# First full version of a fused ViT block: patch embedding, causal attention and a top-2 mixture of experts on five hand-synchronised engines

A Trainium2 kernel in raw Bass, reviewed for correctness before it was run.

## The reference

~~~python
import numpy as np
import jax
import jax.numpy as jnp
def _softmax(x, axis=-1):
    return jax.nn.softmax(x, axis=axis)
def _gelu(x):
    return jax.nn.gelu(x, approximate=True)
def _silu(x):
    return jax.nn.silu(x)
def _sigmoid(x):
    return jax.nn.sigmoid(x)
def _layernorm(x, axis=-1, eps=1e-05):
    m = jnp.mean(x, axis=axis, keepdims=True)
    v = jnp.var(x, axis=axis, keepdims=True)
    return (x - m) / jnp.sqrt(v + eps)
def _scatter_add(tgt, idx, src, axis=0):
    return tgt.at[idx].add(src)
def _segment_sum(src, seg, n):
    return jax.ops.segment_sum(src, seg, n)
kernel_name = 'mk_vit_tower_d1_tok_img768_r4_859951'
def setup_inputs(seed: int=0):
    np.random.seed(seed)
    _w = jnp.asarray
    def _rec_inputs():
        import jax
        import jax.numpy as jnp
        _rk = jax.random.key(seed)
        x = -0.000222058 + 0.999998 * jax.random.normal(jax.random.fold_in(_rk, 1), (16, 3, 112, 112), jnp.float32)
        return x
    x = _rec_inputs()
    def _L0_tok_setup():
        import jax, jax.numpy as jnp
        import numpy as np
        from jax import lax
        HIDDEN = 192
        C_IN = 3
        PATCH = 16
        SIDE = 32
        NUM_PATCHES = SIDE * SIDE
        def _position_ids(nb_h, nb_w):
            boundaries = np.arange(1.0 / SIDE, 1.0, 1.0 / SIDE, dtype=np.float32)
            frac_h = np.arange(0.0, 1.0 - 1e-06, 1.0 / nb_h, dtype=np.float32)
            frac_w = np.arange(0.0, 1.0 - 1e-06, 1.0 / nb_w, dtype=np.float32)
            bh = np.searchsorted(boundaries, frac_h, side='right')
            bw = np.searchsorted(boundaries, frac_w, side='right')
            return jnp.asarray((bh[:, None] * SIDE + bw).reshape(-1), dtype=jnp.int32)
        key = jax.random.key(seed)
        k1, k2, k3 = jax.random.split(key, 3)
        pixel_values = jax.random.normal(k1, (32, C_IN, 128, 128), dtype=jnp.float32)
        conv_w = jax.random.normal(k2, (HIDDEN, C_IN, PATCH, PATCH), dtype=jnp.float32) * 0.02
        conv_b = jnp.zeros((HIDDEN,), dtype=jnp.float32)
        pos_table = jax.random.normal(k3, (NUM_PATCHES, HIDDEN), dtype=jnp.float32) * 0.02
        return {'pixel_values': pixel_values, 'conv_w': conv_w, 'conv_b': conv_b, 'pos_table': pos_table}
    _L0_tok_all = _L0_tok_setup()
    _L0_tok_in = {k: v for k, v in _L0_tok_all.items() if k in ('conv_w', 'conv_b', 'pos_table')}
    del _L0_tok_all
    def _L0_attn_setup():
        import jax, jax.numpy as jnp
        import numpy as np
        D_HEAD = 64
        IGNORE = -100000.0
        key = jax.random.key(seed)
        ks = jax.random.split(key, 5)
        B, S, D, H, M = (2, 512, 192, 12, D_HEAD)
        scale = 0.05
        return {'x': jax.random.normal(ks[0], (B, S, D), jnp.float32), 'W_Q': jax.random.normal(ks[1], (H, D, M), jnp.float32) * scale, 'b_Q': jnp.zeros((H, M), jnp.float32), 'W_K': jax.random.normal(ks[2], (H, D, M), jnp.float32) * scale, 'b_K': jnp.zeros((H, M), jnp.float32), 'W_V': jax.random.normal(ks[3], (H, D, M), jnp.float32) * scale, 'b_V': jnp.zeros((H, M), jnp.float32), 'W_O': jax.random.normal(ks[4], (H, M, D), jnp.float32) * scale, 'b_O': jnp.zeros((D,), jnp.float32)}
    _L0_attn_all = _L0_attn_setup()
    _L0_attn_in = {k: v for k, v in _L0_attn_all.items() if k in ('W_Q', 'b_Q', 'W_K', 'b_K', 'W_V', 'b_V', 'W_O', 'b_O')}
    del _L0_attn_all
    def _L0_ffn_setup():
        import jax, jax.numpy as jnp
        import numpy as np
        import math
        B, S, D = (4, 1024, 192)
        E = 8
        TOP_K = 2
        H = 512
        CAP_F = 1.25
        EPS = 1e-06
        ALPHA = 1.0
        key = jax.random.key(seed)
        k0, k1, k2, k3 = jax.random.split(key, 4)
        x = jax.random.normal(k0, (B, S, D), jnp.float32)
        gate_w = jax.random.normal(k1, (E, D), jnp.float32) * 0.02
        w13 = jax.random.normal(k2, (E, 2 * H, D), jnp.float32) * 0.02
        w2 = jax.random.normal(k3, (E, D, H), jnp.float32) * 0.02
        norm_w = jnp.ones((E, D), jnp.float32)
        return {'x': x, 'gate_w': gate_w, 'w13': w13, 'w2': w2, 'norm_w': norm_w}
    _L0_ffn_all = _L0_ffn_setup()
    _L0_ffn_in = {k: v for k, v in _L0_ffn_all.items() if k in ('gate_w', 'w13', 'w2', 'norm_w')}
    del _L0_ffn_all
    return {'x': x, 'L0_tok_conv_w': _L0_tok_in['conv_w'], 'L0_tok_conv_b': _L0_tok_in['conv_b'], 'L0_tok_pos_table': _L0_tok_in['pos_table'], 'L0_attn_W_Q': _L0_attn_in['W_Q'], 'L0_attn_b_Q': _L0_attn_in['b_Q'], 'L0_attn_W_K': _L0_attn_in['W_K'], 'L0_attn_b_K': _L0_attn_in['b_K'], 'L0_attn_W_V': _L0_attn_in['W_V'], 'L0_attn_b_V': _L0_attn_in['b_V'], 'L0_attn_W_O': _L0_attn_in['W_O'], 'L0_attn_b_O': _L0_attn_in['b_O'], 'L0_ffn_gate_w': _L0_ffn_in['gate_w'], 'L0_ffn_w13': _L0_ffn_in['w13'], 'L0_ffn_w2': _L0_ffn_in['w2'], 'L0_ffn_norm_w': _L0_ffn_in['norm_w']}
def reference(x, L0_tok_conv_w, L0_tok_conv_b, L0_tok_pos_table, L0_attn_W_Q, L0_attn_b_Q, L0_attn_W_K, L0_attn_b_K, L0_attn_W_V, L0_attn_b_V, L0_attn_W_O, L0_attn_b_O, L0_ffn_gate_w, L0_ffn_w13, L0_ffn_w2, L0_ffn_norm_w):
    import jax
    import jax.numpy as jnp
    def _L0_tok_ref(pixel_values, conv_w, conv_b, pos_table):
        import jax, jax.numpy as jnp
        import numpy as np
        from jax import lax
        HIDDEN = 192
        C_IN = 3
        PATCH = 16
        SIDE = 32
        NUM_PATCHES = SIDE * SIDE
        def _position_ids(nb_h, nb_w):
            boundaries = np.arange(1.0 / SIDE, 1.0, 1.0 / SIDE, dtype=np.float32)
            frac_h = np.arange(0.0, 1.0 - 1e-06, 1.0 / nb_h, dtype=np.float32)
            frac_w = np.arange(0.0, 1.0 - 1e-06, 1.0 / nb_w, dtype=np.float32)
            bh = np.searchsorted(boundaries, frac_h, side='right')
            bw = np.searchsorted(boundaries, frac_w, side='right')
            return jnp.asarray((bh[:, None] * SIDE + bw).reshape(-1), dtype=jnp.int32)
        B, _, H, W = pixel_values.shape
        nb_h, nb_w = (H // PATCH, W // PATCH)
        patches = lax.conv_general_dilated(pixel_values, conv_w, window_strides=(PATCH, PATCH), padding='VALID', dimension_numbers=('NCHW', 'OIHW', 'NCHW'))
        patches = patches + conv_b[None, :, None, None]
        embeddings = patches.reshape(B, HIDDEN, nb_h * nb_w).transpose(0, 2, 1)
        pos_ids = _position_ids(nb_h, nb_w)
        pos_emb = pos_table[pos_ids]
        return embeddings + pos_emb[None, :, :]
    def _L0_attn_ref(x, W_Q, b_Q, W_K, b_K, W_V, b_V, W_O, b_O):
        import jax, jax.numpy as jnp
        import numpy as np
        D_HEAD = 64
        IGNORE = -100000.0
        q = jnp.einsum('bqd,hdm->bqhm', x, W_Q) + b_Q
        k = jnp.einsum('bkd,hdm->bkhm', x, W_K) + b_K
        v = jnp.einsum('bkd,hdm->bkhm', x, W_V) + b_V
        scores = jnp.einsum('bqhm,bkhm->bhqk', q, k) / jnp.sqrt(jnp.asarray(D_HEAD, q.dtype))
        S = x.shape[1]
        causal = jnp.arange(S)[:, None] >= jnp.arange(S)[None, :]
        scores = jnp.where(causal[None, None, :, :], scores, jnp.asarray(IGNORE, scores.dtype))
        pattern = jax.nn.softmax(scores, axis=-1)
        z = jnp.einsum('bhqk,bkhm->bqhm', pattern, v)
        attn_out = jnp.einsum('bqhm,hmd->bqd', z, W_O) + b_O
        return attn_out
    def _L0_ffn_ref(x, gate_w, w13, w2, norm_w):
        import jax, jax.numpy as jnp
        import numpy as np
        import math
        B, S, D = (4, 1024, 192)
        E = 8
        TOP_K = 2
        H = 512
        CAP_F = 1.25
        EPS = 1e-06
        ALPHA = 1.0
        Bx, Sx, Dx = x.shape
        N = Bx * Sx
        cap = int(math.ceil(CAP_F * TOP_K * N / E))
        xf = x.reshape(N, Dx)
        logits = xf.astype(jnp.float32) @ gate_w.T
        probs = jax.nn.softmax(logits, axis=-1)
        top_p, top_i = jax.lax.top_k(probs, TOP_K)
        w = top_p / jnp.sum(top_p, axis=-1, keepdims=True)
        flat_e = top_i.reshape(-1)
        onehot = jax.nn.one_hot(flat_e, E, dtype=jnp.int32)
        pos = jnp.take_along_axis(jnp.cumsum(onehot, axis=0) - 1, flat_e[:, None], axis=1)[:, 0]
        keep = pos < cap
        didx = flat_e * cap + jnp.minimum(pos, cap - 1)
        safe = jnp.where(keep, didx, E * cap)
        x_rep = jnp.repeat(xf, TOP_K, axis=0)
        buf = jnp.zeros((E * cap + 1, Dx), x.dtype).at[safe].set(x_rep)
        buf = buf[:-1].reshape(E, cap, Dx)
        z = 2.0 * buf
        z = z * jax.lax.rsqrt(jnp.mean(z * z, axis=-1, keepdims=True) + EPS)
        z = z * norm_w[:, None, :]
        gu = jnp.einsum('ecd,ehd->ech', z, w13)
        g, u = jnp.split(gu, 2, axis=-1)
        y = buf + ALPHA * jnp.einsum('ech,edh->ecd', jax.nn.silu(g) * u, w2)
        y_tok = y.reshape(E * cap, Dx)[didx]
        cw = (w.reshape(-1) * keep.astype(w.dtype)).astype(x.dtype)
        out = (cw[:, None] * y_tok).reshape(N, TOP_K, Dx).sum(axis=1)
        return out.reshape(Bx, Sx, Dx)
    h = _L0_tok_ref(x, L0_tok_conv_w, L0_tok_conv_b, L0_tok_pos_table)
    h = h + _L0_attn_ref(_layernorm(h, axis=-1), L0_attn_W_Q, L0_attn_b_Q, L0_attn_W_K, L0_attn_b_K, L0_attn_W_V, L0_attn_b_V, L0_attn_W_O, L0_attn_b_O)
    h = h + _L0_ffn_ref(_layernorm(h, axis=-1), L0_ffn_gate_w, L0_ffn_w13, L0_ffn_w2, L0_ffn_norm_w)
    return h
_drawn_inputs = setup_inputs
def setup_inputs(seed=0):
    import zlib
    import numpy as np
    out = dict(_drawn_inputs(seed))
    spreads = {'L0_tok_conv_b': (0.0, 0.1),
     'L0_attn_b_Q': (0.0, 0.1),
     'L0_attn_b_K': (0.0, 0.8),
     'L0_attn_b_V': (0.0, 0.1),
     'L0_attn_b_O': (0.0, 0.1),
     'L0_ffn_norm_w': (1.0, 0.6)}
    factors = {'L0_ffn_w13': 6.888, 'L0_ffn_w2': 6.884}
    for name, (base, spread) in spreads.items():
        noise = np.random.default_rng([zlib.crc32(name.encode()), seed]).standard_normal(out[name].shape)
        drawn = base * np.exp(spread * noise) if base else spread * noise
        out[name] = jnp.asarray(drawn.astype(out[name].dtype))
    for name, factor in factors.items():
        out[name] = (out[name] * factor).astype(out[name].dtype)
    return out
~~~

## The kernel

A first version; none has passed the check yet.

The kernel runs the whole block in one launch. Image pairs go in two halves of four through convolution, layer norm, attention, residual and routing. Chosen rows are scattered into per-expert slots in DRAM. Eight experts then run two at a time with double-buffered weights and slots, and the results are gathered back and combined with the router shares. Every engine has its own instruction stream, and semaphores counted from the loop index let the stages of neighbouring pairs overlap without barriers.

~~~python
from contextlib import ExitStack
import numpy as np
import concourse.bass as bass
from concourse import mybir
IMAGES, CHANNELS, SIDE, PATCH = 16, 3, 112, 16
PER_SIDE = SIDE // PATCH
TOK = PER_SIDE * PER_SIDE
D = 192
HEADS, DH = 12, 64
HP = HEADS // 2
EXPERTS, TOPK, HID = 8, 2, 512
N = IMAGES * TOK
CAP = -(-5 * TOPK * N // (4 * EXPERTS))
GRID = 32
PT = 2 * TOK
PAIRS = IMAGES // 2
PH = 4
HALVES = PAIRS // PH
SLOT = 64
CK = D // 2
KC = CHANNELS * PATCH * PATCH // 128
STRIDE = 256
EROWS = (CAP + 1) // 2
EC = 2 * EROWS
JT = HID // 128
FAR = float(1 << 20)
LN_EPS, RMS_EPS = 1e-5, 1e-6
IGNORE = -100000.0
def vit_block(nc, patches, conv_w, conv_b, pos, w_q, w_k, w_v, w_o, b_q, b_k, b_v, b_o, gate, w13, w2,
              eye, causal, before, expert_no, out):
    f32, bf16, u32 = mybir.dt.float32, mybir.dt.bfloat16, mybir.dt.uint32
    ALU, ACT, AX = mybir.AluOpType, mybir.ActivationFunctionType, mybir.AxisListType
    slot_x = nc.dram_tensor("slot_x", [EXPERTS * STRIDE, D], f32, kind="Internal").ap()
    slot_y = nc.dram_tensor("slot_y", [EXPERTS * STRIDE, D], f32, kind="Internal").ap()
    with ExitStack() as ctx:
        def sb(name, shape, dt=f32):
            return ctx.enter_context(nc.sbuf_tensor(name, shape, dt))
        def sem(name):
            return ctx.enter_context(nc.semaphore(name))
        convw = sb("convw", [128, KC, D])
        posb = sb("posb", [PT, D])
        convb = sb("convb", [PT, D])
        wq = sb("wq", [CK, 2, HEADS * DH])
        wk = sb("wk", [CK, 2, HEADS * DH])
        wv = sb("wv", [CK, 2, HEADS * DH])
        wo = sb("wo", [128, HP, D])
        bq = sb("bq", [128, HP])
        bk = sb("bk", [128, HP])
        bv = sb("bv", [128, HP])
        bo = sb("bo", [PT, D])
        gatew = sb("gatew", [CK, 2, EXPERTS])
        ident = sb("ident", [128, 128])
        mask = sb("mask", [128, TOK])
        earlier = sb("earlier", [PT, PT], bf16)
        ones = sb("ones", [PT, PT], bf16)
        eno = sb("eno", [PT, TOPK, EXPERTS])
        mhalf = sb("mhalf", [PT, 1])
        zeros = sb("zeros", [128, EXPERTS * STRIDE * D // 512])
        xp = sb("xp", [128, PH, KC, PT])
        h = sb("h", [PT, PH, D])
        hb = sb("hb", [PT, PH, D])
        y = sb("y", [PT, 2, D])
        yT = sb("yT", [CK, 2, PH, 128])
        qT = sb("qT", [128, HP, PH, 2, SLOT])
        kB = sb("kB", [128, HP, PH, 2, 2, TOK])
        v = sb("v", [128, PH, HEADS * DH])
        stats = sb("stats", [PT, 2, 6])
        mv = sb("mv", [PT, 2, 2])
        ve = sb("ve", [PT, 2])
        rstd = sb("rstd", [PT, 2])
        sm = sb("sm", [128, 2, HEADS, TOK])
        sx = sb("sx", [128, 2, HEADS, TOK])
        prob = sb("prob", [128, 2, HEADS, SLOT])
        smax = sb("smax", [128, 2, HEADS])
        ssum = sb("ssum", [128, 2, HEADS])
        srec = sb("srec", [128, 2, HEADS])
        probT = sb("probT", [128, HEADS, 2, TOK])
        zT = sb("zT", [128, 2, HP, PT])
        h2 = sb("h2", [PT, PH, D])
        y2 = sb("y2", [PT, PH, D])
        y2T = sb("y2T", [CK, 2, PT])
        sq = sb("sq", [PT, D])
        ssq = sb("ssq", [PT, 2])
        msq = sb("msq", [PT, 2])
        rrms = sb("rrms", [PT, 2])
        stats2 = sb("stats2", [PT, 2, 6])
        mv2 = sb("mv2", [PT, 2, 2])
        ve2 = sb("ve2", [PT, 2])
        rstd2 = sb("rstd2", [PT, 2])
        zn = sb("zn", [PT, 2, D])
        lg = sb("lg", [PT, 2, EXPERTS])
        top = sb("top", [PT, 2, 8])
        topi = sb("topi", [PT, 2, 8], u32)
        chosen = sb("chosen", [PT, 2, TOPK])
        oneh = sb("oneh", [PT, 2, TOPK, EXPERTS])
        both = sb("both", [PT, 2, EXPERTS], bf16)
        seen = sb("seen", [PT, EXPERTS], bf16)
        gap = sb("gap", [PT, 2])
        ratio = sb("ratio", [PT, 2])
        picked = sb("picked", [PT, TOPK, EXPERTS])
        place = sb("place", [PT, TOPK])
        kept = sb("kept", [PT, TOPK])
        far = sb("far", [PT, TOPK])
        slotf = sb("slotf", [PT, TOPK])
        slotg = sb("slotg", [PT, TOPK])
        slot = sb("slot", [PT, 2, TOPK], u32)
        wsum = sb("wsum", [PT, 1])
        share = sb("share", [PT, TOPK])
        cw = sb("cw", [PT, TOPK])
        csum = sb("csum", [PT, 1])
        slot_all = sb("slot_all", [PT, PAIRS, TOPK], u32)
        cw_all = sb("cw_all", [PT, PAIRS, TOPK])
        base = sb("base", [PT, PAIRS, D])
        W13 = 2 * HID
        w13s = sb("w13s", [CK, 2, 2 * W13 + 2])
        w2s = sb("w2s", [128, 2, JT, D])
        xe = sb("xe", [128, 2, 2, D])
        zeT = sb("zeT", [CK, 2, 2, EC])
        sg = sb("sg", [128, 4, EC])
        hT = sb("hT", [128, 2, JT, EC])
        ye = sb("ye", [128, 2, 2, D])
        got = sb("got", [PT, PAIRS, TOPK, D])
        part = sb("part", [PT, 2, D])
        res = sb("res", [PT, PAIRS, D])
        ps = ctx.enter_context(nc.psum_tensor("ps", [128, 8, 512], f32))
        ld_conv, ld_qkv, ld_wo, ld_const, ld_gate = (sem(f"ld_{x}") for x in ("conv", "qkv", "wo", "const", "gate"))
        ld_x = [sem(f"ld_x{p}") for p in range(PH)]
        ld_w = [sem(f"ld_w{j}") for j in range(2)]
        ld_e = [sem(f"ld_e{j}") for j in range(2)]
        zeroed = sem("zeroed")
        posb_ready, sets, cleared = sem("posb_ready"), sem("sets"), sem("cleared")
        conv_done, yt_done, v_done, qk_done = (sem(x) for x in ("conv_done", "yt_done", "v_done", "qk_done"))
        s_done, pt_done, z_done, wo_done = (sem(x) for x in ("s_done", "pt_done", "z_done", "wo_done"))
        y2t_done, lg_done, before_done = (sem(x) for x in ("y2t_done", "lg_done", "before_done"))
        h_ready, mv_ready, rstd_ready, y_ready, hb_ready = (sem(x) for x in ("h_ready", "mv_ready", "rstd_ready", "y_ready", "hb_ready"))
        yT_ready, v_ready, q_ready, k_ready = (sem(x) for x in ("yT_ready", "v_ready", "q_ready", "k_ready"))
        sm_ready, sx_ready, exp_ready, p_ready = (sem(x) for x in ("sm_ready", "sx_ready", "exp_ready", "p_ready"))
        pta_ready, ptd_ready, z_ready = (sem(x) for x in ("pta_ready", "ptd_ready", "z_ready"))
        h2_ready, mv2_ready, rstd2_ready, y2_ready = (sem(x) for x in ("h2_ready", "mv2_ready", "rstd2_ready", "y2_ready"))
        y2T_ready, ssq_ready, rrms_ready, zn_ready = (sem(x) for x in ("y2T_ready", "ssq_ready", "rrms_ready", "zn_ready"))
        lg_ready, both_ready, gap_ready, ratio_ready = (sem(x) for x in ("lg_ready", "both_ready", "gap_ready", "ratio_ready"))
        before_read, slot_ready, seen_ready, base_ready = (sem(x) for x in ("before_read", "slot_ready", "seen_ready", "base_ready"))
        scattered = [[sem(f"scattered{a}{k}") for k in range(TOPK)] for a in range(2)]
        dve_seq, pool_seq = sem("dve_seq"), sem("pool_seq")
        held = sem("held")
        et_done, gu_done, down_done = sem("et_done"), sem("gu_done"), sem("down_done")
        zeT_ready, sg_ready, hT_ready, ye_ready = (sem(x) for x in ("zeT_ready", "sg_ready", "hT_ready", "ye_ready"))
        stored = [sem(f"stored{j}") for j in range(2)]
        gathered = [sem(f"gathered{t}") for t in range(PAIRS)]
        part_ready, res_ready, out_done = sem("part_ready"), sem("res_ready"), sem("out_done")
        CONST_LOADS = 11
        block = ctx.enter_context(nc.Block())
        @block.sync
        def _(sp):
            def load_x(p, pair):
                sp.dma_start(xp[:, p], patches[pair]).then_inc(ld_x[p], 16)
            def load_expert(j, e):
                sp.dma_start(w13s[:, j], w13[e]).then_inc(ld_w[j], 16)
                sp.dma_start(w2s[:, j], w2[e]).then_inc(ld_w[j], 16)
            def load_slots(j, e):
                sp.dma_start(xe[:, j], slot_x[bass.ds(e * STRIDE, STRIDE), :].rearrange("(p two) d -> p two d", two=2)).then_inc(ld_e[j], 16)
            def store_expert(j, e):
                sp.dma_start(slot_y[bass.ds(e * STRIDE, STRIDE), :].rearrange("(p two) d -> p two d", two=2), ye[:, j]).then_inc(stored[j], 16)
            sp.dma_start(convw[:], conv_w).then_inc(ld_conv, 16)
            load_x(0, 0)
            load_x(1, 1)
            load_x(2, 2)
            load_x(3, 3)
            sp.dma_start(wv[:], w_v).then_inc(ld_qkv, 16)
            sp.dma_start(wq[:], w_q).then_inc(ld_qkv, 16)
            sp.dma_start(wk[:], w_k).then_inc(ld_qkv, 16)
            sp.dma_start(wo[:], w_o).then_inc(ld_wo, 16)
            load_expert(0, 0)
            load_expert(1, 1)
            sp.wait_ge(cleared, 1)
            for q in range(4):
                sp.dma_start(slot_x.rearrange("(q p r) d -> q p (r d)", q=4, p=128)[q], zeros[:]).then_inc(zeroed, 16)
            for p in range(PH):
                sp.wait_ge(conv_done, p + 1)
                load_x(p, PH + p)
            for a in range(2):
                for k in range(TOPK):
                    sp.wait_ge(scattered[a][k], 16 * PAIRS // 2)
            load_slots(0, 0)
            load_slots(1, 1)
            with sp.Fori(0, EXPERTS // 2 - 1) as m:
                for j in range(2):
                    sp.wait_ge(et_done, 2 * m + j + 1)
                    load_slots(j, 2 * m + 2 + j)
                for j in range(2):
                    sp.wait_ge(down_done, 2 * m + j + 1)
                    load_expert(j, 2 * m + 2 + j)
                    sp.wait_ge(ye_ready, 2 * m + j + 1)
                    store_expert(j, 2 * m + j)
            for j in range(2):
                sp.wait_ge(ye_ready, EXPERTS - 1 + j)
                store_expert(j, EXPERTS - 2 + j)
            for t in range(PAIRS):
                sp.wait_ge(res_ready, t + 1)
                sp.dma_start(out[t * PT:(t + 1) * PT, :], res[:, t, :]).then_inc(out_done, 16)
            sp.wait_ge(out_done, 16 * PAIRS)
        @block.tensor
        def _(pe):
            mm = nc.tensor.matmul
            def conv(g, p):
                pe.wait_ge(ld_x[p], 16 * (g + 1))
                if p == 0:
                    pe.wait_ge(h2_ready, PH * g)
                    pe.wait_ge(before_read, PH * g)
                    pe.wait_ge(y2T_ready, PH * g)
                    pe.wait_ge(lg_ready, PH * g)
                if p >= 2:
                    pe.wait_ge(h_ready, PH * g + p - 1)
                for c in range(KC):
                    last = mm(ps[0:PT, 6 + p % 2, 0:D], xp[:, p, c, :], convw[:, c, :], start=(c == 0), stop=(c == KC - 1))
                last.then_inc(conv_done, 1)
            def transpose_y(g, p):
                pe.wait_ge(y_ready, PH * g + p + 1)
                if p == 0:
                    pe.wait_ge(sm_ready, PH * g)
                if p >= 2:
                    pe.wait_ge(yT_ready, PH * g + p - 1)
                for c in range(2):
                    last = nc.tensor.transpose(ps[0:CK, p % 2, c * PT:(c + 1) * PT], y[:, p % 2, c * CK:(c + 1) * CK], ident[0:PT, 0:PT])
                last.then_inc(yt_done, 1)
            def values(g, p):
                pe.wait_ge(yT_ready, PH * g + p + 1)
                if p == 0:
                    pe.wait_ge(pta_ready, PH * g)
                    pe.wait_ge(ptd_ready, PH * g)
                    pe.wait_ge(z_ready, PH * g)
                if p >= 2:
                    pe.wait_ge(v_ready, PH * g + p - 1)
                for j in range(2):
                    for c in range(2):
                        last = mm(ps[:, 2 + 2 * (p % 2) + j, 0:384], yT[:, c, p, :], wv[:, c, 384 * j:384 * (j + 1)], start=(c == 0), stop=(c == 1))
                last.then_inc(v_done, 1)
            def queries_keys(g):
                pe.wait_ge(yT_ready, PH * g + PH)
                pe.wait_ge(v_ready, PH * g + PH)
                for n in range(2 * HP):
                    w, ready, hp = (wk, k_ready, n // 2) if n % 2 else (wq, q_ready, n // 2)
                    if n >= 6:
                        pe.wait_ge(ready, HP * g + hp - 2)
                    for c in range(2):
                        last = mm(ps[:, n % 6, 0:PH * PT].rearrange("p (s t) -> p s t", t=TOK), w[:, c, 128 * hp:128 * (hp + 1)],
                                  yT[:, c].rearrange("p a (i s) -> p (a i) s", i=2)[:, :, 0:TOK], start=(c == 0), stop=(c == 1))
                    last.then_inc(qk_done, 1)
            def scores(g, p):
                if p == 0:
                    pe.wait_ge(q_ready, HP * g + HP)
                    pe.wait_ge(k_ready, HP * g + HP)
                else:
                    pe.wait_ge(sm_ready, PH * g + p)
                for hp in range(HP):
                    for i in range(2):
                        last = mm(ps[SLOT * i:SLOT * (i + 1), hp // 3, (hp % 3) * PT:(hp % 3 + 1) * PT], qT[:, hp, p, i, :],
                                  kB[:, hp, p, i].rearrange("p a t -> p (a t)"), start=True, stop=True)
                last.then_inc(s_done, 1)
            def transpose_p(g, p):
                pe.wait_ge(p_ready, PH * g + p + 1)
                if p >= 1:
                    pe.wait_ge(pta_ready, PH * g + p)
                    pe.wait_ge(ptd_ready, PH * g + p)
                for hp in range(HP):
                    last = nc.tensor.transpose(ps[:, 2 + hp // 3, (hp % 3) * 128:(hp % 3 + 1) * 128],
                                               prob[:, p % 2, 2 * hp:2 * hp + 2].rearrange("p a t -> p (a t)"), ident[:])
                last.then_inc(pt_done, 1)
            def outputs(g, p):
                pe.wait_ge(pta_ready, PH * g + p + 1)
                pe.wait_ge(ptd_ready, PH * g + p + 1)
                if p >= 1:
                    pe.wait_ge(z_ready, PH * g + p)
                for hp in range(HP):
                    for a in range(2):
                        hd = 2 * hp + a
                        last = mm(ps[DH * a:DH * (a + 1), 4 + hp // 3, (hp % 3) * PT:(hp % 3 + 1) * PT],
                                  v[:, p, DH * hd:DH * (hd + 1)], probT[:, hd].rearrange("p i t -> p (i t)"), start=True, stop=True)
                last.then_inc(z_done, 1)
            def project(g, p):
                pe.wait_ge(z_ready, PH * g + p + 1)
                if p >= 1:
                    pe.wait_ge(h2_ready, PH * g + p)
                if p >= 2:
                    pe.wait_ge(before_read, PH * g + p - 1)
                for c in range(HP):
                    last = mm(ps[0:PT, 6, 0:D], zT[:, p % 2, c, :], wo[:, c, :], start=(c == 0), stop=(c == HP - 1))
                last.then_inc(wo_done, 1)
            def transpose_y2(g, p):
                pe.wait_ge(y2_ready, PH * g + p + 1)
                if p >= 1:
                    pe.wait_ge(lg_ready, PH * g + p)
                for c in range(2):
                    last = nc.tensor.transpose(ps[0:CK, 7, c * PT:(c + 1) * PT], y2[:, p, c * CK:(c + 1) * CK], ident[0:PT, 0:PT])
                last.then_inc(y2t_done, 1)
            def logits(g, p):
                pe.wait_ge(y2T_ready, PH * g + p + 1)
                for c in range(2):
                    last = mm(ps[0:PT, 7, 256:256 + EXPERTS], y2T[:, c, :], gatew[:, c, :], start=(c == 0), stop=(c == 1))
                last.then_inc(lg_done, 1)
            def count_before(g, p):
                pe.wait_ge(both_ready, PH * g + p + 1)
                pe.wait_ge(seen_ready, PH * g + p)
                pe.wait_ge(h2_ready, PH * g + min(p + 2, PH))
                mm(ps[0:PT, 6, 256:256 + EXPERTS], earlier[:], both[:, p % 2, :], start=True, stop=False)
                mm(ps[0:PT, 6, 256:256 + EXPERTS], ones[:], seen[:], start=False, stop=True).then_inc(before_done, 1)
            pe.wait_ge(ld_conv, 16)
            pe.wait_ge(ld_const, 16 * CONST_LOADS)
            pe.wait_ge(sets, 2)
            with pe.Fori(0, HALVES) as g:
                for p in range(PH + 2):
                    if p < PH:
                        conv(g, p)
                    if p == 0:
                        pe.wait_ge(ld_qkv, 48)
                    if p >= 2:
                        values(g, p - 2)
                    if 1 <= p <= PH:
                        transpose_y(g, p - 1)
                queries_keys(g)
                pe.wait_ge(ld_wo, 16)
                for s in range(-2, PH + 3):
                    if 0 <= s < PH:
                        transpose_p(g, s)
                    if 0 <= s - 3 < PH:
                        count_before(g, s - 3)
                    if 0 <= s + 2 < PH:
                        scores(g, s + 2)
                    if 0 <= s - 2 < PH:
                        transpose_y2(g, s - 2)
                    if 0 <= s < PH:
                        outputs(g, s)
                    if 0 <= s - 2 < PH:
                        logits(g, s - 2)
                    if 0 <= s - 1 < PH:
                        project(g, s - 1)
            def transpose_x(m, j):
                pe.wait_ge(ld_e[j], 16 * (m + 1))
                pe.wait_ge(zeT_ready, 2 * m)
                for c in range(2):
                    for r in range(2):
                        last = nc.tensor.transpose(ps[0:CK, j, c * EC + r * EROWS:c * EC + (r + 1) * EROWS],
                                                   xe[0:EROWS, j, r, c * CK:(c + 1) * CK], ident[0:EROWS, 0:EROWS])
                last.then_inc(et_done, 1)
            def gate_up(m, j):
                pe.wait_ge(zeT_ready, 2 * m + j + 1)
                pe.wait_ge(ld_w[j], 32 * (m + 1))
                for jt in range(JT):
                    n = JT * j + jt
                    pe.wait_ge(hT_ready, 2 * JT * m + max(0, n - 3))
                    for part_ in range(2):
                        for c in range(2):
                            at = c * W13 + part_ * HID + 128 * jt
                            last = mm(ps[:, 2 + n % 4, part_ * EC:(part_ + 1) * EC], w13s[:, j, at:at + 128], zeT[:, j, c, :],
                                      start=(c == 0), stop=(c == 1))
                    last.then_inc(gu_done, 1)
            def down(m, j):
                pe.wait_ge(hT_ready, 2 * JT * m + JT * (j + 1))
                pe.wait_ge(ye_ready, 2 * m)
                for r in range(2):
                    for jt in range(JT):
                        last = mm(ps[0:EROWS, 6 + j, r * D:(r + 1) * D], hT[:, j, jt, r * EROWS:(r + 1) * EROWS], w2s[:, j, jt, :],
                                  start=(jt == 0), stop=(jt == JT - 1))
                last.then_inc(down_done, 1)
            pe.wait_ge(before_read, PAIRS)
            pe.wait_ge(lg_ready, PAIRS)
            with pe.Fori(0, EXPERTS // 2) as m:
                transpose_x(m, 0)
                transpose_x(m, 1)
                gate_up(m, 0)
                gate_up(m, 1)
                down(m, 0)
                down(m, 1)
        @block.scalar
        def _(act):
            A = nc.scalar.activation
            for dst, src in ((ident, eye), (posb, pos), (convb, conv_b), (bq, b_q), (bk, b_k), (bv, b_v), (bo, b_o),
                             (gatew, gate), (mask, causal), (earlier, before), (eno, expert_no)):
                act.dma_start(dst[:], src).then_inc(ld_const, 16)
            act.wait_ge(ld_const, 16 * CONST_LOADS)
            act.wait_ge(sets, 2)
            def bank_tokens(b):
                return ps[:, b, 0:PH * PT].rearrange("p (s t) -> p s t", t=TOK)
            with act.Fori(0, HALVES) as g:
                for p in range(PH + 1):
                    if p < PH:
                        act.wait_ge(yt_done, PH * g + p + 1)
                        A(yT[:, :, p, :].rearrange("q c (i s) -> q c i s", i=2)[:, :, :, 0:TOK],
                          ps[0:CK, p % 2, 0:2 * PT].rearrange("q (c i t) -> q c i t", c=2, i=2), ACT.Copy).then_inc(yT_ready, 1)
                    if p >= 1:
                        q = p - 1
                        act.wait_ge(v_done, PH * g + q + 1)
                        A(v[:, q, :].rearrange("r (j n) -> r j n", j=2), ps[:, 2 + 2 * (q % 2):4 + 2 * (q % 2), 0:384], ACT.Copy).then_inc(v_ready, 1)
                for hp in range(HP):
                    act.wait_ge(qk_done, 2 * HP * g + 2 * hp + 1)
                    A(qT[:, hp].rearrange("q a i s -> q (a i) s")[:, :, 0:TOK], bank_tokens(2 * hp % 6), ACT.Identity,
                      bias=bq[:, hp:hp + 1]).then_inc(q_ready, 1)
                for s in range(-2, PH + 3):
                    if 0 <= s < PH:
                        act.wait_ge(pt_done, PH * g + s + 1)
                        if s >= 1:
                            act.wait_ge(z_done, PH * g + s)
                        for a in range(2):
                            last = A(probT[SLOT:SLOT + TOK, a::2, 1, :].rearrange("k (b h) t -> k b h t", b=2),
                                     ps[SLOT * a:SLOT * a + TOK, 2:4, 0:384].rearrange("k b (h q) -> k b h q", q=128)[:, :, :, SLOT:SLOT + TOK], ACT.Copy)
                        last.then_inc(pta_ready, 1)
                    if 0 <= s - 2 < PH:
                        act.wait_ge(y2t_done, PH * g + s - 1)
                        if s > 2:
                            act.wait_ge(lg_done, PH * g + s - 2)
                        A(y2T[:], ps[0:CK, 7, 0:2 * PT].rearrange("q (c t) -> q c t", c=2), ACT.Copy).then_inc(y2T_ready, 1)
                    if 0 <= s + 2 < PH:
                        p = s + 2
                        act.wait_ge(sx_ready, PH * g + p + 1)
                        act.wait_ge(pt_done, PH * g + max(p - 1, 0))
                        A(prob[:, p % 2, :, 0:TOK], sx[:, p % 2], ACT.Exp).then_inc(exp_ready, 1)
                    if 0 <= s - 2 < PH:
                        p = s - 2
                        act.wait_ge(gap_ready, PH * g + p + 1)
                        act.wait_ge(base_ready, PH * g + max(p - 1, 0))
                        A(ratio[:, p % 2:p % 2 + 1], gap[:, p % 2:p % 2 + 1], ACT.Exp).then_inc(ratio_ready, 1)
                    if 0 <= s - 1 < PH:
                        p = s - 1
                        act.wait_ge(y2_ready, PH * g + p + 1)
                        act.wait_ge(rrms_ready, PH * g + p)
                        A(sq[:], y2[:, p, :], ACT.Square, scale=2.0, accum_out=ssq[:, p % 2:p % 2 + 1]).then_inc(ssq_ready, 1)
            with act.Fori(0, EXPERTS // 2) as m:
                for j in range(2):
                    act.wait_ge(et_done, 2 * m + j + 1)
                    act.wait_ge(ld_w[j], 32 * (m + 1))
                    act.wait_ge(gu_done, 2 * JT * m)
                    for c in range(2):
                        last = A(zeT[:, j, c, :], ps[0:CK, j, c * EC:(c + 1) * EC], ACT.Copy, scale=w13s[:, j, 2 * W13 + c:2 * W13 + c + 1])
                    last.then_inc(zeT_ready, 1)
                for j in range(2):
                    for jt in range(JT):
                        n = JT * j + jt
                        act.wait_ge(gu_done, 2 * JT * m + n + 1)
                        act.wait_ge(hT_ready, 2 * JT * m + max(0, n - 3))
                        A(sg[:, n % 4, :], ps[:, 2 + n % 4, 0:EC], ACT.Silu).then_inc(sg_ready, 1)
                for j in range(2):
                    act.wait_ge(down_done, 2 * m + j + 1)
                    act.wait_ge(stored[j], 16 * m)
                    A(ye[0:EROWS, j], ps[0:EROWS, 6 + j, 0:2 * D].rearrange("q (r d) -> q r d", r=2), ACT.Copy).then_inc(ye_ready, 1)
        @block.gpsimd
        def _(pool):
            P = nc.gpsimd
            P.memset(zeros[:], 0.0).then_inc(cleared, 1)
            P.memset(qT[:], 0.0)
            P.memset(yT[:], 0.0)
            P.memset(prob[:], 0.0)
            P.memset(ones[:], 1.0)
            P.memset(seen[:], 0.0)
            P.memset(mhalf[:], -0.5).then_inc(sets, 1)
            P.memset(ye[:], 0.0)
            P.memset(got[:], 0.0).then_inc(pool_seq, 1)
            pool.wait_ge(pool_seq, 1)
            pool.wait_ge(ld_const, 16 * CONST_LOADS)
            SEQ = 3 * PH
            with pool.Fori(0, HALVES) as g:
                n = 1
                def power(out_, in_, scale, eps, want):
                    nonlocal n
                    tmp = {0: ve, 1: ve2, 2: msq}[want[0]]
                    a = want[1]
                    P.tensor_scalar(tmp[:, a:a + 1], in_, scale, eps, ALU.mult, ALU.add).then_inc(pool_seq, 1)
                    n += 1
                    pool.wait_ge(pool_seq, SEQ * g + n)
                    return P.tensor_tensor(out_, tmp[:, a:a + 1], mhalf[:], ALU.pow)
                for p in range(PH):
                    a = p % 2
                    pool.wait_ge(mv_ready, PH * g + p + 1)
                    pool.sem_inc(held, 1)
                    power(rstd[:, a:a + 1], mv[:, a, 1:2], 1.0, LN_EPS, (0, a)).then_inc(rstd_ready, 1)
                    pool.wait_ge(h_ready, PH * g + p + 1)
                    P.tensor_tensor(hb[:, p, :], h[:, p, :], bo[:], ALU.add).then_inc(hb_ready, 1)
                for s in range(1, PH + 3):
                    if 0 <= s - 2 < PH:
                        p = s - 2
                        pool.wait_ge(ssq_ready, PH * g + p + 1)
                        pool.sem_inc(held, 1)
                        power(rrms[:, p % 2:p % 2 + 1], ssq[:, p % 2:p % 2 + 1], 1.0 / D, RMS_EPS, (2, p % 2)).then_inc(rrms_ready, 1)
                    if 0 <= s - 1 < PH:
                        p = s - 1
                        pool.wait_ge(mv2_ready, PH * g + p + 1)
                        pool.sem_inc(held, 1)
                        power(rstd2[:, p % 2:p % 2 + 1], mv2[:, p % 2, 1:2], 1.0, LN_EPS, (1, p % 2)).then_inc(rstd2_ready, 1)
                    if 0 <= s - 3 < PH:
                        p = s - 3
                        pool.wait_ge(before_done, PH * g + p + 1)
                        P.tensor_tensor(seen[:], seen[:], both[:, p % 2, :], ALU.add).then_inc(seen_ready, 1)
                        pool.wait_ge(zeroed, 64)
                        pool.wait_ge(zn_ready, PH * g + p + 1)
                        pool.wait_ge(slot_ready, PH * g + p + 1)
                        pool.sem_inc(held, 1)
                        for k in range(TOPK):
                            P.indirect_dma_start(slot_x, bass.IndirectOffsetOnAxis(slot[:, p % 2, k:k + 1], 0), zn[:, p % 2, :], None,
                                                 bounds_check=EXPERTS * STRIDE - 1, oob_is_err=False).then_inc(scattered[p % 2][k], 16)
                assert n - 1 == SEQ
            for j in range(2):
                pool.wait_ge(stored[j], 16 * EXPERTS // 2)
            pool.wait_ge(base_ready, PAIRS)
            for t in range(PAIRS):
                for k in range(TOPK):
                    P.indirect_dma_start(got[:, t, k, :], None, slot_y, bass.IndirectOffsetOnAxis(slot_all[:, t, k:k + 1], 0),
                                         bounds_check=EXPERTS * STRIDE - 1, oob_is_err=False).then_inc(gathered[t], 16)
        @block.vector
        def _(dve):
            V = nc.vector
            V.memset(kB[:], 0.0)
            V.memset(probT[:], 0.0)
            dve.wait_ge(ld_const, 16 * CONST_LOADS)
            V.tensor_tensor(posb[:], posb[:], convb[:], ALU.add).then_inc(sets, 1)
            dve.wait_ge(sets, 2)
            SEQ = 17 * PH
            with dve.Fori(0, HALVES) as g:
                n = 0
                def then(ins, plain=False):
                    nonlocal n
                    n += 1
                    ins.then_inc(dve_seq, 1)
                    dve.wait_ge(dve_seq, SEQ * g + n)
                    if plain:
                        dve.sem_inc(held, 1)
                def embed(p):
                    dve.wait_ge(conv_done, PH * g + p + 1)
                    V.tensor_tensor(h[:, p, :], ps[0:PT, 6 + p % 2, 0:D], posb[:], ALU.add).then_inc(h_ready, 1)
                    dve.wait_ge(h_ready, PH * g + p + 1)
                    then(V.bn_stats(stats[:, p % 2, :], h[:, p, :]), plain=True)
                    V.bn_aggr(mv[:, p % 2, :], stats[:, p % 2, :]).then_inc(mv_ready, 1)
                def norm(p):
                    dve.wait_ge(rstd_ready, PH * g + p + 1)
                    if p >= 2:
                        dve.wait_ge(yt_done, PH * g + p - 1)
                    V.tensor_scalar(y[:, p % 2, :], h[:, p, :], mv[:, p % 2, 0:1], rstd[:, p % 2:p % 2 + 1], ALU.subtract, ALU.mult).then_inc(y_ready, 1)
                def keys(hp):
                    dve.wait_ge(qk_done, 2 * HP * g + 2 * hp + 2)
                    src = ps[:, (2 * hp + 1) % 6, 0:PH * PT].rearrange("q (s t) -> q s t", t=TOK)
                    for a in range(2):
                        rows = slice(DH * a, DH * (a + 1))
                        last = V.tensor_scalar(kB[rows, hp].rearrange("q p i a t -> q (p i) a t")[:, :, a, :], src[rows], bk[rows, hp:hp + 1], None, ALU.add)
                    last.then_inc(k_ready, 1)
                def soften(p):
                    a = p % 2
                    dve.wait_ge(s_done, PH * g + p + 1)
                    for b in range(2):
                        last = V.scalar_tensor_tensor(sm[:, a, 6 * b:6 * b + 6, :], ps[:, b, 0:3 * PT].rearrange("q (h t) -> q h t", t=TOK), DH ** -0.5,
                                                      mask[:, None, :].to_broadcast([128, 6, TOK]), ALU.mult, ALU.add)
                    last.then_inc(sm_ready, 1)
                    dve.wait_ge(sm_ready, PH * g + p + 1)
                    then(V.reduce_max(smax[:, a, :], sm[:, a], AX.X))
                    dve.wait_ge(exp_ready, PH * g + max(p - 1, 0))
                    V.tensor_tensor(sx[:, a], sm[:, a], smax[:, a, :, None].to_broadcast([128, HEADS, TOK]), ALU.subtract).then_inc(sx_ready, 1)
                def normalise(p):
                    a = p % 2
                    dve.wait_ge(exp_ready, PH * g + p + 1)
                    then(V.reduce_sum(ssum[:, a, :], prob[:, a, :, 0:TOK], AX.X))
                    then(V.reciprocal(srec[:, a, :], ssum[:, a, :]))
                    V.tensor_tensor(prob[:, a, :, 0:TOK], prob[:, a, :, 0:TOK], srec[:, a, :, None].to_broadcast([128, HEADS, TOK]), ALU.mult).then_inc(p_ready, 1)
                def transposed(p):
                    dve.wait_ge(pt_done, PH * g + p + 1)
                    dve.wait_ge(pta_ready, PH * g + p + 1)
                    for a in range(2):
                        last = V.tensor_copy(probT[0:TOK, a::2, 0, :].rearrange("k (b h) t -> k b h t", b=2),
                                             ps[SLOT * a:SLOT * a + TOK, 2:4, 0:384].rearrange("k b (h q) -> k b h q", q=128)[:, :, :, 0:TOK])
                    last.then_inc(ptd_ready, 1)
                def attended(p):
                    dve.wait_ge(z_done, PH * g + p + 1)
                    dve.wait_ge(wo_done, PH * g + max(p - 1, 0))
                    V.tensor_tensor(zT[:, p % 2].rearrange("q (b h) t -> q b h t", b=2), ps[:, 4:6, 0:3 * PT].rearrange("q b (h t) -> q b h t", t=PT),
                                    bv[:].rearrange("q (b h) -> q b h", b=2)[:, :, :, None].to_broadcast([128, 2, 3, PT]), ALU.add).then_inc(z_ready, 1)
                def residual(p):
                    dve.wait_ge(wo_done, PH * g + p + 1)
                    dve.wait_ge(hb_ready, PH * g + p + 1)
                    V.tensor_tensor(h2[:, p, :], ps[0:PT, 6, 0:D], hb[:, p, :], ALU.add).then_inc(h2_ready, 1)
                    dve.wait_ge(h2_ready, PH * g + p + 1)
                    then(V.bn_stats(stats2[:, p % 2, :], h2[:, p, :]), plain=True)
                    V.bn_aggr(mv2[:, p % 2, :], stats2[:, p % 2, :]).then_inc(mv2_ready, 1)
                def norm2(p):
                    dve.wait_ge(rstd2_ready, PH * g + p + 1)
                    V.tensor_scalar(y2[:, p, :], h2[:, p, :], mv2[:, p % 2, 0:1], rstd2[:, p % 2:p % 2 + 1], ALU.subtract, ALU.mult).then_inc(y2_ready, 1)
                def rms(p):
                    dve.wait_ge(rrms_ready, PH * g + p + 1)
                    for k in range(TOPK):
                        dve.wait_ge(scattered[p % 2][k], 16 * (PH // 2 * g + p // 2))
                    V.tensor_scalar(zn[:, p % 2, :], y2[:, p, :], rrms[:, p % 2:p % 2 + 1], 2.0, ALU.mult, ALU.mult).then_inc(zn_ready, 1)
                def choose(p):
                    a = p % 2
                    dve.wait_ge(lg_done, PH * g + p + 1)
                    V.tensor_copy(lg[:, a, :], ps[0:PT, 7, 256:256 + EXPERTS]).then_inc(lg_ready, 1)
                    dve.wait_ge(lg_ready, PH * g + p + 1)
                    dve.sem_inc(held, 1)
                    then(V.max(top[:, a, :], lg[:, a, :]))
                    dve.wait_ge(ratio_ready, PH * g + max(p - 1, 0))
                    V.tensor_tensor(gap[:, a:a + 1], top[:, a, 1:2], top[:, a, 0:1], ALU.subtract).then_inc(gap_ready, 1)
                    then(V.max_index(topi[:, a, :], top[:, a, :], lg[:, a, :]))
                    then(V.tensor_copy(chosen[:, a, :], topi[:, a, 0:TOPK]))
                    then(V.tensor_tensor(oneh[:, a], eno[:], chosen[:, a, :, None].to_broadcast([PT, TOPK, EXPERTS]), ALU.is_equal))
                    dve.wait_ge(seen_ready, PH * g + max(p - 1, 0))
                    V.tensor_tensor(both[:, a, :], oneh[:, a, 0, :], oneh[:, a, 1, :], ALU.add).then_inc(both_ready, 1)
                def place_rows(p):
                    a = p % 2
                    dve.wait_ge(before_done, PH * g + p + 1)
                    V.tensor_tensor(picked[:], oneh[:, a], ps[0:PT, 6, 256:256 + EXPERTS][:, None, :].to_broadcast([PT, TOPK, EXPERTS]), ALU.mult).then_inc(before_read, 1)
                    dve.wait_ge(before_read, PH * g + p + 1)
                    then(V.reduce_sum(place[:], picked[:], AX.X))
                    V.tensor_scalar(kept[:], place[:], float(CAP), None, ALU.is_lt)
                    V.tensor_scalar(far[:], place[:], float(CAP), FAR, ALU.is_ge, ALU.mult)
                    then(V.scalar_tensor_tensor(slotf[:], chosen[:, a, :], float(STRIDE), place[:], ALU.mult, ALU.add))
                    then(V.tensor_tensor(slotg[:], slotf[:], far[:], ALU.add))
                    for k in range(TOPK):
                        dve.wait_ge(scattered[a][k], 16 * (PH // 2 * g + p // 2))
                    V.tensor_copy(slot[:, a, :], slotg[:]).then_inc(slot_ready, 1)
                    V.tensor_copy(slot_all[:, PH * g + p, :], slotg[:])
                    dve.wait_ge(ratio_ready, PH * g + p + 1)
                    then(V.tensor_scalar(wsum[:], ratio[:, a:a + 1], 1.0, None, ALU.add))
                    then(V.reciprocal(share[:, 0:1], wsum[:]))
                    then(V.tensor_tensor(share[:, 1:2], share[:, 0:1], ratio[:, a:a + 1], ALU.mult))
                    then(V.tensor_tensor(cw[:], share[:], kept[:], ALU.mult))
                    V.tensor_copy(cw_all[:, PH * g + p, :], cw[:])
                    then(V.reduce_sum(csum[:], cw[:], AX.X))
                    V.scalar_tensor_tensor(base[:, PH * g + p, :], y2[:, p, :], csum[:], h2[:, p, :], ALU.mult, ALU.add).then_inc(base_ready, 1)
                for p in range(PH + 1):
                    if p < PH:
                        embed(p)
                    if p >= 1:
                        norm(p - 1)
                for hp in range(HP):
                    keys(hp)
                for s in range(-2, PH + 3):
                    if 0 <= s < PH:
                        transposed(s)
                    if 0 <= s + 1 < PH:
                        normalise(s + 1)
                    if 0 <= s - 3 < PH:
                        place_rows(s - 3)
                    if 0 <= s + 2 < PH:
                        soften(s + 2)
                    if 0 <= s - 2 < PH:
                        rms(s - 2)
                    if 0 <= s < PH:
                        attended(s)
                    if 0 <= s - 1 < PH:
                        residual(s - 1)
                    if 0 <= s - 2 < PH:
                        choose(s - 2)
                    if 0 <= s - 1 < PH:
                        norm2(s - 1)
                assert n == SEQ, n
            with dve.Fori(0, EXPERTS // 2) as m:
                for j in range(2):
                    dve.wait_ge(down_done, 2 * m)
                    for jt in range(JT):
                        k = JT * j + jt
                        dve.wait_ge(sg_ready, 2 * JT * m + k + 1)
                        V.tensor_tensor(hT[:, j, jt, :], sg[:, k % 4, :], ps[:, 2 + k % 4, EC:2 * EC], ALU.mult).then_inc(hT_ready, 1)
            dve.wait_ge(base_ready, PAIRS)
            for t in range(PAIRS):
                dve.wait_ge(gathered[t], 16 * TOPK)
                V.scalar_tensor_tensor(part[:, t % 2, :], got[:, t, 0, :], cw_all[:, t, 0:1], base[:, t, :], ALU.mult, ALU.add).then_inc(part_ready, 1)
                dve.wait_ge(part_ready, t + 1)
                V.scalar_tensor_tensor(res[:, t, :], got[:, t, 1, :], cw_all[:, t, 1:2], part[:, t % 2, :], ALU.mult, ALU.add).then_inc(res_ready, 1)
def kernel(x, L0_tok_conv_w, L0_tok_conv_b, L0_tok_pos_table, L0_attn_W_Q, L0_attn_b_Q, L0_attn_W_K, L0_attn_b_K,
           L0_attn_W_V, L0_attn_b_V, L0_attn_W_O, L0_attn_b_O, L0_ffn_gate_w, L0_ffn_w13, L0_ffn_w2, L0_ffn_norm_w):
    import concourse.bacc as bacc
    from concourse.bass_utils import run_bass_kernel_spmd
    A = np.asarray
    px = A(x).reshape(PAIRS, 2, CHANNELS, PER_SIDE, PATCH, PER_SIDE, PATCH).transpose(0, 2, 4, 6, 1, 3, 5)
    px = px.reshape(PAIRS, KC, 128, PT).transpose(0, 2, 1, 3)
    cell = np.arange(PER_SIDE) * GRID // PER_SIDE
    ids = (cell[:, None] * GRID + cell).reshape(-1)
    pos = A(L0_tok_pos_table)[np.concatenate([ids, ids])]
    def rows(a):
        return np.broadcast_to(A(a), (PT, D))
    def qkv(w):
        return A(w).transpose(1, 0, 2).reshape(2, CK, HEADS * DH).transpose(1, 0, 2)
    def head_bias(b):
        return A(b).reshape(HP, 128).T
    w13 = A(L0_ffn_w13).transpose(0, 2, 1).reshape(EXPERTS, 2, CK, 2 * HID).transpose(0, 2, 1, 3).reshape(EXPERTS, CK, 4 * HID)
    nw = A(L0_ffn_norm_w).reshape(EXPERTS, 2, CK).transpose(0, 2, 1)
    causal = np.zeros((128, TOK), np.float32)
    tri = np.where(np.arange(TOK)[:, None] >= np.arange(TOK), 0.0, IGNORE)
    causal[0:TOK], causal[SLOT:SLOT + TOK] = tri, tri
    arrays = {
        "patches": px,
        "conv_w": A(L0_tok_conv_w).reshape(D, KC, 128).transpose(2, 1, 0),
        "conv_b": rows(L0_tok_conv_b),
        "pos": pos,
        "w_q": qkv(L0_attn_W_Q), "w_k": qkv(L0_attn_W_K), "w_v": qkv(L0_attn_W_V),
        "w_o": A(L0_attn_W_O).reshape(HP, 128, D).transpose(1, 0, 2),
        "b_q": head_bias(L0_attn_b_Q), "b_k": head_bias(L0_attn_b_K), "b_v": head_bias(L0_attn_b_V),
        "b_o": rows(L0_attn_b_O),
        "gate": A(L0_ffn_gate_w).T.reshape(2, CK, EXPERTS).transpose(1, 0, 2),
        "w13": np.concatenate([w13, nw], axis=2),
        "w2": A(L0_ffn_w2).transpose(0, 2, 1).reshape(EXPERTS, JT, 128, D).transpose(0, 2, 1, 3),
        "eye": np.eye(128, dtype=np.float32),
        "causal": causal,
        "before": np.triu(np.ones((PT, PT), np.float32), 1).astype(mybir.dt.np(mybir.dt.bfloat16)),
        "expert_no": np.broadcast_to(np.arange(EXPERTS, dtype=np.float32), (PT, TOPK, EXPERTS)),
    }
    nc = bacc.Bacc("TRN2", target_bir_lowering=False, num_devices=1)
    feed, args = {}, []
    for name, a in arrays.items():
        feed[name] = np.ascontiguousarray(a)
        args.append(nc.dram_tensor(name, feed[name].shape, mybir.dt.from_np(feed[name].dtype), kind="ExternalInput").ap())
    out = nc.dram_tensor("out", (N, D), mybir.dt.float32, kind="ExternalOutput").ap()
    vit_block(nc, *args, out)
    got = run_bass_kernel_spmd(nc, [feed], core_ids=[0])
    return got.results[0]["out"].reshape(IMAGES, TOK, D)
~~~

## The check

The check is the build for the chip, then a run in the instruction-level simulator with its race detector on. The run must end, and the outputs must be finite and agree with the reference within bounds. The ways it can end:

A. it passes
B. a data race: two accesses to the same memory (SBUF, PSUM or DRAM) that nothing orders, a PSUM bank conflict among them
C. a semaphore race: a wait that different increments can meet, or an increment or clear that is not ordered with a wait and can change what the wait sees
D. deadlock or hang: instructions wait on each other for ever, whether the build finds the cycle, the simulator stops, or the run times out
E. NaN or inf turns up in an output or on the way
F. wrong values: finite, but they differ from the reference by more than the check allows
G. a read of memory that was never written or still holds another tile's data, or an access out of bounds
H. the build refuses the kernel: no space, an operand or instruction that the hardware rules do not allow, or a check of the builder such as low-precision accumulation
I. the chip stops the program with an error

## The review, before the run

**Space.** The SBUF tensors sum to about 204,800 bytes per partition. The Trainium skill's SBUF page gives about 208 KiB (212,992) usable, so they fit with little spare. `ps` takes all eight PSUM banks. About 87 semaphores are used.

**PSUM banks.**
- Bank 6 is the tightest. `project` waits `h2_ready`, and from p=2 also `before_read` at p-1. `count_before` waits `h2_ready` at `min(p + 2, PH)`.
- `count_before(3)` follows `count_before(2)` with no direct `before_read` wait. It needs `both_ready` 4, which `choose(3)` gives after `place_rows(2)` on the same queue, so the read is over.
- Bank 7 is chained by `y2T_ready` and `lg_ready`.
- Banks 2 and 3 are read by two engines, but `transposed` waits `pta_ready`, so the reads do not overlap.
- In the expert phase ScalarE and VectorE share a bank. The `hT` multiply waits `sg_ready`, and `gate_up` waits `hT_ready` at n-3.
- For q/k, n≥6 waits for the same-parity copy of hp-3, which is the right bank.
- At the half boundary, `conv` at p=0 waits four counters at `PH * g`.

**Counts.**
- VectorE: 1+1+2+1+4+8 = 17 `then` calls per pair, matching `SEQ = 17 * PH`.
- Pool: 12 powers per half after the initial 1, matching `SEQ = 3 * PH`.
- Constants: 11 loads. `ld_qkv` reaches 48, and `ld_w[j]` gains 32 per expert.
- `scattered[a][k]` gets two DMAs per half, 64 in all. The reuse waits of `16 * (PH // 2 * g + p // 2)` name only DMAs already issued.
- `gathered[t]` is waited at its full 32. `stored[j]` ends at 64.
- `held` is incremented by two engines but never waited on.

**Deadlock.** The skewed order s=-2..6 was walked on all engines.
- At s=3 PE blocks in `count_before(0)` for `choose(0)`, which VectorE reaches at s=2. That needs `project(1)`, already issued.
- At s=4 `project(3)` needs `before_read` 2, and `place_rows(1)` comes before `residual(3)`.
- Pool's `scatter(0)` sits behind `mv2_ready` 3, which does not depend on it.
- The expert loop prefetches after `et_done` and `down_done`. No cycle was found.

**Buffers reused in flight.** `zn` and `slot` wait on the scatters. `prob` waits `pt_done`, `zT` waits `wo_done`, and `ye` waits `stored`. `xe` waits `et_done`, and `w13s`/`w2s` wait `down_done`. `sq` waits `rrms_ready`. Same-engine read-after-write goes through `then` or an explicit wait. `far` and `kept` lean on in-order completion of `slotf`.

**Uninitialised reads.** The pads of `yT`, `qT`, `prob`, `kB` and `probT` are set before `sets` reaches 2. `ye` rows 123–127 and `got` are cleared before Pool enters its loop. `slot_x` is zeroed in four DMAs, and Pool waits `zeroed` 64. The stores cover every row of `slot_y`.

**Maths.**
- CAP = ceil(7840/32) = 245. Slots are 2p+r with 123 rows each, so 246 columns; transpose, down and store agree.
- Position is the strict lower count plus `seen`, token-major as in the reference. The bf16 counts stay at 8 or below per cell and are exact.
- Shares are 1/(1+r) and r/(1+r), which equals the renormalised top-2.
- Dropped rows get an index past 2047, leave zeros in `got`, and have zero in `cw`.
- Position cells 0,4,9,13,18,22,27 match searchsorted. The norm weight enters as the per-partition scale of `zeT`.
- A routing flip from rounding is unlikely over 784 tokens.

**Least trust.** The two scatters per pair, and those of neighbouring pairs, write `slot_x` with nothing between them. Their rows are disjoint (unique expert and place), so byte-accurate tracking accepts them; a whole-tensor view would not. After that come builder limits: register-valued waits on particular instructions (the reason suggested by `held`), `ACT.Copy` with a tensor scale, and `ALU.pow` on Pool. No line shown contradicts them.

Chances: A 0.62, B 0.10, C 0.05, D 0.04, E 0.02, F 0.05, G 0.03, H 0.08, I 0.01.

Forecast: A.

## The result

The version passed the check.

## Why

The version built, ran to its end without a race report, and matched the reference. No earlier try or cut-down run is shown, so the orderings below come from the code, and every slip named is not run.

**Bank 6.** `project` writes columns 0–191 and `count_before` writes columns 256–263 of the same bank, both read by VectorE. The line that carries weight is `pe.wait_ge(before_read, PH * g + p - 1)` in `project`. At p=2 its other waits, `z_ready` and `h2_ready`, are met by VectorE's step s=2, while `place_rows(0)` reads the bank at s=3. Without the wait, PE could write the bank during that read. In the other direction, `both_ready` for p comes from `choose(p)`, which follows `residual(min(p + 1, 3))` on VectorE, and `count_before` waits the matching `h2_ready` itself, so the earlier projection has been read.

**Banks read by two engines.** `transposed` waits `pta_ready` before reading banks 2 and 3, so ScalarE is done with them. In the expert phase VectorE waits `sg_ready` before reading the up half of a bank whose gate half ScalarE reads. Dropping the `pta_ready` wait would let both engines read one bank at once.

**Expert ring.** Group n uses bank `2 + n % 4`. The wait `hT_ready, 2 * JT * m + max(0, n - 3)` makes group n-4 consumed first. With n-4 in place of n-3, group 4 could overwrite bank 2 before VectorE had read group 0.

**DMA counts.** Each `scattered[a][k]` has at most one scatter in flight. Pair p+2 needs a new `zn_ready`, and `rms` gives that only after waiting `16 * (PH // 2 * g + p // 2)`. `ld_const`, `ld_qkv`, `zeroed` and `gathered[t]` carry several transfers but are waited only at their full totals: 176, 48, 64 and 32. One scatter semaphore for everything would have let parts of different transfers meet a wait.

**Loop counts.** VectorE calls `then` 17 times per pair and Pool calls `power` 12 times per half, matching both `SEQ` values. The two asserts check this while the kernel is built. One missed call would trip the assert.

**Padding.** `yT`, `qT`, `prob`, `kB` and `probT` are cleared before `sets` reaches 2, and later writes cover only 49 of each 64 token positions along the free axis of `yT`, `qT` and `prob`, only the own head's block of `kB` and only the own image's block of `probT`. Without the `yT` memset, `values` would read memory that was never written, which the simulator fills with NaN. The zeros in `probT` would not remove a NaN in the padding rows of `v`, since zero times NaN is NaN.

**Slots.** CAP is 245 and each expert has 246 columns in a stride of 256. The load, transpose, `down` and store all use row 2p+r. Every row of `slot_x` is zeroed before Pool passes `pool.wait_ge(zeroed, 64)`. Dropped rows get an index beyond 2047, so `got` keeps its zeros there and `cw` is zero.

**Not settled.** Scatters of different k and of neighbouring pairs into `slot_x` are not ordered among themselves. Their rows are distinct, and the check accepted them, but the pass does not show whether the detector follows rows or how it treats such writes at all. It does not show whether any row was dropped on these inputs. It does not show how close any routing decision came to a flip, or what the `held` increments are for.

## On a chip

The pass leaves open on a chip the accuracy of the `Exp` and `Silu` tables and of fp32 matmuls near a routing tie, and the unordered scatters in flight together; no chip run is shown. For the scatters, the Trainium skill's page "DMA: Bandwidth & Descriptors" requires unique indices within one scatter and says transfers under 512 bytes become read-modify-write. By the code the kept indices are unique and each row is 768 bytes.

## The review in hindsight

The forecast of A was right. What decided it was walking the skewed schedule on every engine and counting the waits: 17 and 12 against the two `SEQ` values, and the chain by which `both_ready` 4 stands in for a missing `before_read` wait in `count_before(3)`. The slot arithmetic of 245, 246 and 256 closed the indexing.

There are two gaps. The review says the scatter waits "name only DMAs already issued", which rules out a hang at those waits but not a wait met by pieces of two transfers. What closes that is that only one scatter per semaphore is in flight, through `rms` and `zn_ready`; the review notes that `zn` and `slot` wait on the scatters but does not draw this from it.

For the builder limits it says "No line shown contradicts them". That is absence of evidence; the pass settled them, not the reading. The review was candid in giving H 0.08 and in placing its least trust in the unordered scatters.

## What to carry to other kernels

Where several stages share a PSUM bank, list each stage's waits and find the wait, or the chain of waits, that stops the next write or a second engine's read, even when columns or data do not overlap. Where several DMAs raise one semaphore, check either that only one is in flight or that each wait is for the full total of everything that can have been issued by then, as with `ld_w[j]` here; the Trainium skill's page "DMA: Bandwidth & Descriptors" says partial completions of two transfers can fill a count between them. Where tokens are padded to a larger tile, check that every pad that is read is set before its first read, and that whatever later instructions write there is zero or is dropped.
